# A change to a kernel

A Trainium2 kernel in Tile for eight cores. Each change is traced through the code before it is run; then its result is given, and at the end why.

## The inputs

From the reference program:

~~~python
kernel_name = 'mk_adaln_ffn_d1_seqx_r4_f74301'
_drawn_inputs = setup_float32
def setup_float32(seed: int=0):
    np.random.seed(seed)
    _w = jnp.asarray
    def _rec_inputs():
        import jax
        import jax.numpy as jnp
        _rk = jax.random.key(0)
        x = -1.394e-06 + 0.9999 * jax.random.normal(jax.random.fold_in(_rk, 1), (16, 256, 512), jnp.float32)
        _lenS = 256 - jax.random.randint(jax.random.fold_in(_rk, 7), (16,), 0, max(1, 256 // 4) + 1, jnp.int32)
        _lenS2 = 256 - jax.random.randint(jax.random.fold_in(_rk, 8), (16,), 0, max(1, 256 // 4) + 1, jnp.int32)
        cond_2048 = -0.00499425 + 1.0058 * jax.random.normal(jax.random.fold_in(_rk, 11), (16, 512), jnp.float32)
        return (x, cond_2048)
    x, cond_2048 = _rec_inputs()
    def _L0_cond_setup():
        import jax, jax.numpy as jnp
        import numpy as np
        B, T, D = (16, 128, 512)
        key = jax.random.key(0)
        k0, k1, k2, k3 = jax.random.split(key, 4)
        scale = 1.0 / np.sqrt(D)
        return {'initial_state': jax.random.normal(k0, (B, D), jnp.float32), 'inputs': jax.random.normal(k1, (B, T, D), jnp.float32), 'W_ih': jax.random.normal(k2, (D, 3 * D), jnp.float32) * scale, 'W_hh': jax.random.normal(k3, (D, 3 * D), jnp.float32) * scale, 'b_ih': jnp.zeros((3 * D,), jnp.float32), 'b_hh': jnp.zeros((3 * D,), jnp.float32)}
    _L0_cond_all = _L0_cond_setup()
    _L0_cond_in = {k: v for k, v in _L0_cond_all.items() if k in ('W_ih', 'W_hh', 'b_ih', 'b_hh')}
    del _L0_cond_all
    def _L0_ffn_setup():
        import jax, jax.numpy as jnp
        import numpy as np
        IN_F, OUT_F = (512, 512)
        N_EXPERTS, RANK, TOP_K = (8, 128, 2)
        key = jax.random.key(0)
        k_x, k_r, k_a, k_b = jax.random.split(key, 4)
        hidden_states = jax.random.normal(k_x, (4, 1024, IN_F), dtype=jnp.float32)
        router_w = jax.random.normal(k_r, (IN_F, N_EXPERTS), dtype=jnp.float32) * IN_F ** (-0.5)
        Wa = jax.random.normal(k_a, (N_EXPERTS, IN_F, RANK), dtype=jnp.float32) * IN_F ** (-0.5)
        Wb = jax.random.normal(k_b, (N_EXPERTS, RANK, OUT_F), dtype=jnp.float32) * RANK ** (-0.5)
        return {'hidden_states': hidden_states, 'router_w': router_w, 'Wa': Wa, 'Wb': Wb}
    _L0_ffn_all = _L0_ffn_setup()
    _L0_ffn_in = {k: v for k, v in _L0_ffn_all.items() if k in ('router_w', 'Wa', 'Wb')}
    del _L0_ffn_all
    return {'x': x, 'cond_2048': cond_2048, 'L0_cond_W_ih': _L0_cond_in['W_ih'], 'L0_cond_W_hh': _L0_cond_in['W_hh'], 'L0_cond_b_ih': _L0_cond_in['b_ih'], 'L0_cond_b_hh': _L0_cond_in['b_hh'], 'L0_ffn_router_w': _L0_ffn_in['router_w'], 'L0_ffn_Wa': _L0_ffn_in['Wa'], 'L0_ffn_Wb': _L0_ffn_in['Wb']}
def setup_float32(seed=0):
    import zlib
    import numpy as np
    out = dict(_drawn_inputs(seed))
    spreads = {'L0_cond_b_ih': (0.0, 0.1), 'L0_cond_b_hh': (0.0, 0.1)}
    factors = {}
    for name, (base, spread) in spreads.items():
        noise = np.random.default_rng([zlib.crc32(name.encode()), seed]).standard_normal(out[name].shape)
        drawn = base * np.exp(spread * noise) if base else spread * noise
        out[name] = jnp.asarray(drawn.astype(out[name].dtype))
    for name, factor in factors.items():
        out[name] = (out[name] * factor).astype(out[name].dtype)
    return out
def setup_inputs():
    return {k: jnp.asarray(v).astype(jnp.bfloat16) for k, v in setup_float32(0).items()}
~~~

## The kernel

This version passes the check below. Parts that the changes do not touch are left out, as marked.

~~~python
from concourse import bass, mybir
from concourse.kernels.custom_comms.mesh import tile_mesh_allgather_device
from concourse.libnrt import PhysicalAddress, get_dma_mask_from_physical
from concourse.masks import make_identity
from concourse.replica_groups import logical_to_physical_core_id
BF = mybir.dt.bfloat16
FP = mybir.dt.float16
F32 = mybir.dt.float32
U32 = mybir.dt.uint32
I32 = mybir.dt.int32
ACT = mybir.ActivationFunctionType
ALU = mybir.AluOpType
ENG = mybir.EngineType
L = 8
SWEEPS = 3
FIRST = 6
TOL = 2.0 ** -8
REDO = 30
STEP_PE = "iZ0 iN0 iN1 iZ1 iR1 iR0 Z00 R10 R00 N00 R01 N01 R11 N11 Z01 N10 Z11 Z10".split()
STEP_ACT = "r0 r1 z0 c0 n0 z1 c1 n1".split()
STEP_DVE = "t0 u0 t1 y0 u1 m0 h0 y1 m1 h1".split()
def input_shard_spec():
    b = ("core_a", "core_b", "hbm")
    return {"x": (b, None, None), "cond_2048": (b, None)}
def place(s):
    if s == 7:
        return 3, 0
    if s == 6:
        return 3, 64
    return s // 2, 64 * (s % 2)
def home(s):
    s = (s + 1) % L
    return s // 2, 64 * (s % 2)
def route_to_rank0(arm):
    me = arm.logical % 8
    phys = logical_to_physical_core_id(arm.logical - me, arm.node_id_4)
    root = PhysicalAddress.from_phys(phys, node_id=arm.node_id_4)
    return me, root, get_dma_mask_from_physical(arm.pa.phys, phys)
HOP = {"PA": .2, "PV": .2, "AV": .152, "VA": .128, "VV": .128, "VP": .149, "AG": .18, "GV": .076, "VG": .15, "AS": .1, "SS": 2.0, "SV": 2.2,
       "PP": 0., "AP": .1, "AA": .15, "GP": .15, "GA": .15, "GG": .1}
class Op:
    def __init__(self, eng, dur, fn, main):
        self.eng, self.dur, self.fn, self.main = eng, dur, fn, main
        self.deps, self.users, self.at, self.rank, self.lift = set(), [], None, 0.0, 0.0
    def ready(self, memo):
        t = memo.get(self)
        if t is None:
            t = 0.0
            for d in self.deps:
                e = (d.at if d.at is not None else d.ready(memo)) + d.dur
                t = max(t, e + HOP.get(d.eng + self.eng, .15))
            memo[self] = t
        return t
class Plan:
    def __init__(self):
        self.ops, self.writer, self.readers = [], {}, {}
    def add(self, eng, dur, fn, r=(), w=(), main=False):
        o = Op(eng, dur, fn, main)
        for k in r:
            if k in self.writer:
                o.deps.add(self.writer[k])
            self.readers.setdefault(k, []).append(o)
        for k in w:
            if k in self.writer:
                o.deps.add(self.writer[k])
            o.deps.update(q for q in self.readers.get(k, ()) if q is not o)
            self.writer[k], self.readers[k] = o, []
        for d in o.deps:
            d.users.append(o)
        o.num = len(self.ops)
        self.ops.append(o)
        return o
    def arrival(self, at, key):
        o = self.add("D", 0.0, None, [], [key])
        o.at = at
    def order(self, queues, slack, free):
        for o in reversed(self.ops):
            o.rank = max((u.rank + HOP.get(o.eng + u.eng, .15) for u in o.users), default=0.) + o.dur
        for o in self.ops:
            o.rank += o.lift
        pos = dict.fromkeys("PAVGS", 0)
        free = dict(free)
        miss = {o: sum(d.at is None for d in o.deps) for o in self.ops}
        open_ = {e: {o for o in self.ops if o.eng == e and not o.main and not miss[o]} for e in "PAVGS"}
        done = []
        total = sum(o.eng != "D" for o in self.ops)
        while len(done) < total:
            best = stuck = None
            memo = {}
            for e in "PAVGS":
                q = queues.get(e, ())
                head = q[pos[e]] if pos[e] < len(q) else None
                ht = max(free[e], head.ready(memo)) if head else None
                fill = None
                for o in open_[e]:
                    t = max(free[e], o.ready(memo))
                    key = (max(t, free[e] + .04), -o.rank, o.num)
                    if fill is None or key < fill[0]:
                        fill = (key, t, o)
                if fill and (head is None or fill[1] + fill[2].dur <= ht + slack):
                    c = (fill[1], e, fill[2])
                elif head is not None and not miss[head]:
                    c = (ht, e, head)
                else:
                    if fill and (stuck is None or fill[1] < stuck[0]):
                        stuck = (fill[1], e, fill[2])
                    continue
                if best is None or c[0] < best[0]:
                    best = c
            t, e, o = best or stuck
            o.at = t
            free[e] = t + o.dur
            if o.main:
                pos[e] += 1
            else:
                open_[e].remove(o)
            for u in o.users:
                miss[u] -= 1
                if not miss[u] and not u.main:
                    open_[u.eng].add(u)
            done.append(o)
        done.sort(key=lambda o: (o.at, o.num))
        return done
def kernel(tc, ins, outs):
    nc = tc.nc
    x, cond = ins["x"], ins["cond_2048"]
    out = outs[0]
    with tc.sbuf_pool(name="w", bufs=1) as wp, tc.psum_pool(name="ps", bufs=1) as ps, \
            tc.tile_pool(name="dr", bufs=1, space=bass.MemoryType.DRAM) as dp:
        BK = [ps.tile([128, 512], F32, name=f"B{i}") for i in range(8)]
        X, Y = BK[6], BK[7]
        zeros = wp.tile([128, 512], BF, name="zeros")
        nc.vector.memset(zeros[:], 0.0)
        bias2 = wp.tile([2, 1536], BF, name="bias2")
        xt = [wp.tile([128, 512], BF, name=f"xt{t}") for t in range(4)]
        xf = [wp.tile([128, 512], BF, name=f"xf{t}") for t in range(4)]
        xr = x[:, :, :].rearrange("b (j s) d -> s j b d", s=L)
        def load_x(t):
            for s in range(L):
                tt, off = place(s)
                if tt == t:
                    nc.sync.dma_start(out=xt[t][off:off + 64, :], in_=xr[s])
        wi = [wp.tile([128, 1536], BF, name=f"wi{k}") for k in range(4)]
        wh = [wp.tile([128, 1536], BF, name=f"wh{k}") for k in range(4)]
        def load_w(dst, name, k):
            nc.sync.dma_start(out=dst[k][:], in_=ins[name][128 * k:128 * k + 128, :])
        small = wp.tile([32, 128], BF, name="small")
        rw = wp.tile([128, 4, 8], BF, name="rw")
        wa = wp.tile([128, 8, 4, 128], BF, name="wa")
        wb = wp.tile([128, 8, 512], BF, name="wb")
        for i, n in enumerate(("L0_cond_b_ih", "L0_cond_b_hh")):
            nc.scalar.dma_start(out=bias2[i:i + 1, :], in_=ins[n][:].rearrange("(o m) -> o m", o=1))
        with tc.manual_schedule(engines={ENG.SP}):
# ... lines 154 to 157 left out
            load_w(wi, "L0_cond_W_ih", 2)
            nc.sync.dma_start(out=small[0:8, :], in_=cond[:, :].rearrange("b (k p) -> (b k) p", p=128))
            for i, n in enumerate(("L0_cond_b_ih", "L0_cond_b_hh")):
                nc.sync.dma_start(out=small[8 + 12 * i:20 + 12 * i, :], in_=ins[n][:].rearrange("(m p) -> m p", p=128))
            load_w(wi, "L0_cond_W_ih", 3)
            load_x(3)
            for k in range(4):
                load_w(wh, "L0_cond_W_hh", k)
            load_x(0)
            nc.sync.dma_start(out=rw[:], in_=ins["L0_ffn_router_w"][:, :].rearrange("(k p) e -> p k e", p=128))
            nc.sync.dma_start(out=wa[:], in_=ins["L0_ffn_Wa"][:, :, :].rearrange("e (k p) r -> p e k r", p=128))
            nc.sync.dma_start(out=wb[:], in_=ins["L0_ffn_Wb"][:, :, :].rearrange("e r d -> r e d"))
            for s in (7, 0, 1, 2, 3, 4, 5, 6):
                t, off = home(s)
                nc.sync.dma_start(out=xf[t][off:off + 64, :], in_=xr[s])
        plan = Plan()
        for key, at in ((("x", 1), 3.9), (("b",), 4.2), (("wi", 0), 5.2), (("wi", 1), 6.4), (("x", 2), 6.9), (("wi", 2), 8.0),
                        (("small",), 8.2), (("wi", 3), 9.3), (("x", 3), 9.7), (("wh", 0), 10.9), (("wh", 1), 12.1),
                        (("wh", 2), 13.3), (("wh", 3), 14.5), (("x", 0), 15.0), (("rw",), 15.3), (("wa",), 21.2), (("wb",), 24.5),
                        (("xf", 0), 26.), (("xf", 1), 27.), (("xf", 2), 28.), (("xf", 3), 29.)):
            plan.arrival(at, key)
        ident = wp.tile([128, 128], BF, name="ident")
        make_identity(nc, ident[:])
        ident16 = wp.tile([128, 128], FP, name="ident16")
        nc.vector.tensor_copy(ident16[:], ident[:])
        ones1 = wp.tile([128, 1], BF, name="ones1")
        nc.vector.memset(ones1[:], 1.0)
        row01 = wp.tile([2, 128], BF, name="row01")
        row0 = wp.tile([2, 128], BF, name="row0")
        nc.vector.memset(row01[:], 1.0)
        nc.vector.memset(row0[:], 0.0)
        nc.vector.memset(row0[0:1, :], 1.0)
        neghalf = wp.tile([128, 1], F32, name="neghalf")
        nc.vector.memset(neghalf[:], -0.5)
        iota = wp.tile([128, 8], F32, name="iota")
        for e in range(8):
            nc.gpsimd.memset(iota[:, e:e + 1], float(e))
        cpad = wp.tile([128, 4, 128], FP, name="cpad")
        nc.gpsimd.memset(cpad[:], 0.0)
        for i in range(10):
            nc.tensor.matmul(X[:], zeros[:, 0:128], zeros[:], start=True, stop=True)
        hist = [wp.tile([128, 4, 130], FP, name=f"hist{t}") for t in range(4)]
        last = wp.tile([128, 4, 64], FP, name="last")
        bcol = wp.tile([128, 24], F32, name="bcol")
        brz = wp.tile([128, 8], F32, name="brz")
        bhc = bcol[:, 20:24]
        bhn = wp.tile([128, 4, 64], BF, name="bhn")
        gi = [[wp.tile([128, 4, 128], FP, name=f"gi{t}_{g}") for g in range(3)] for t in range(4)]
        xT = [wp.tile([128, 4, 128], BF, name=f"xT{t}") for t in range(4)]
        def m4(b):
            return b[:].rearrange("p (m n) -> p m n", m=4)
        def bank_key(b):
            return ("RNZ"[b // 2], b % 2) if b < 6 else ("XY"[b - 6], 0)
        def turn(t, b):
            ptb = BK[b][:].bitcast(BF)
            def pe():
                for k in range(4):
                    nc.tensor.transpose(ptb[:, 128 * k:128 * k + 128], xt[t][:, 128 * k:128 * k + 128], ident[:])
            plan.add("P", .264, pe, [("x", t)], [bank_key(b)])
            plan.add("V", .331, lambda: nc.vector.tensor_copy(xT[t][:].rearrange("p k n -> p (k n)"), ptb[:, 0:512]),
                     [bank_key(b)], [("xT", t)])
        def project_bias(g, b):
            pg = m4(BK[b])
            def pe():
                for m in range(4):
                    nc.tensor.matmul(pg[:, m, :], bias2[:, 512 * g + 128 * m:512 * g + 128 * m + 128],
                                     (row0 if g == 2 else row01)[:], start=(m == 0), stop=False, skip_group_check=True)
            plan.add("P", .264, pe, [("b",)], [bank_key(b)])
        def project(t, g, k, b, first=False):
            pg = m4(BK[b])
            def pe():
# ... lines 229 to 232 left out
        def project_out_bias(t, g, b):
            plan.add("V", .602, lambda: nc.vector.tensor_tensor(
                gi[t][g][:], m4(BK[b]), brz[:, 4 * g:4 * g + 4].unsqueeze(2).to_broadcast([128, 4, 128]), ALU.add),
                [bank_key(b), ("brz",)], [("gi", t, g)])
        def project_out(t, g, b, eng):
            f = nc.scalar.copy if eng == "A" else nc.vector.tensor_copy
            plan.add(eng, .478 if eng == "A" else .6, lambda: f(gi[t][g][:], m4(BK[b])), [bank_key(b)], [("gi", t, g)])
        HS = [slice(0, 2), slice(2, 4)]
        def state(s):
            t, off = home(s)
            off += 2 if t == 0 else 0
            return hist[t][:, :, off:off + 64]
        sc = {}
        def scan_gates(t, banks):
            for nm in ("r", "z", "c", "u", "n", "v"):
                sc[nm, t] = wp.tile([128, 4, 128], FP, name=f"sc{nm}{t}")
            S = lambda nm, h: sc[nm, t][:, HS[h], :]
            P = [m4(BK[b]) for b in banks]
            K = [bank_key(b) for b in banks]
# ... lines 252 to 255 left out
                    plan.add("V", .263, lambda m=m: nc.vector.scalar_tensor_tensor(
                        sc["u", t][:, m, :], sc["r", t][:, m, :], bcol[:, 20 + m:21 + m], P[2][:, m, :], ALU.mult, ALU.add),
                        [k("r"), K[2], ("bhc",)], [k("u") + (m,)])
# ... lines 259 to 263 left out
                plan.add("V", .135, lambda h=h: nc.vector.tensor_scalar(S("c", h), S("z", h), -1.0, 1.0, ALU.mult, ALU.add),
                         [k("z")], [k("c")])
                plan.add("V", .202, lambda h=h: nc.vector.tensor_mul(S("v", h), S("c", h), S("n", h)), [k("c"), k("n")], [k("v")])
        G1, G2, G3 = (0, 1, 2), (3, 4, 5), (6, 7, 0)
        turn(1, 6)
        for G in (G1, G2):
# ... lines 270 to 272 left out
        for t, G in ((1, G1), (2, G2)):
# ... lines 274 to 278 left out
            plan.add("P", .066, lambda: nc.tensor.transpose(pstb[:, 0:32], small[:], ident[0:32, 0:32]), [("small",)], [("X", 0)])
            plan.add("V", .07, lambda: nc.vector.tensor_copy(bcol[:], pstb[:, 8:32]), [("X", 0)], [("bhc",)])
            plan.add("V", .073, lambda: nc.vector.tensor_copy(hist[0][:, :, 0:2], pstb[:, 0:8].rearrange("p (b k) -> p k b", b=2)),
                     [("X", 0)], [("h0",)])
            plan.add("V", .2, lambda: nc.vector.tensor_copy(bhn[:], bhc.unsqueeze(2).to_broadcast([128, 4, 64])), [("bhc",)], [("bhn",)])
            plan.add("V", .07, lambda: nc.vector.tensor_add(brz[:], bcol[:, 0:8], bcol[:, 12:20]), [("bhc",)], [("brz",)])
# ... lines 285 to 290 left out
        for h in range(2):
            cur, ck = sc["v", 1][:, HS[h], 0:64], ("v", 1, h, "sc")
            for s in range(3, FIRST):
                t, off = place(s)
                p = wp.tile([128, 2, 64], FP, name=f"scp{s}{h}")
                k = lambda nm: (nm, t, h, "sc")
                new = state(s)[:, HS[h], :]
                plan.add("V", .135, lambda p=p, cur=cur, t=t, off=off, h=h: nc.vector.tensor_mul(
                    p[:], sc["z", t][:, HS[h], off:off + 64], cur), [k("z"), ck], [("p", s, h)])
                plan.add("V", .135, lambda p=p, new=new, t=t, off=off, h=h: nc.vector.tensor_add(
                    new, p[:], sc["v", t][:, HS[h], off:off + 64]), [k("v"), ("p", s, h)], [("h", s, h)])
# ... lines 302 to 304 left out
        def project_all(t, banks):
            for g, b in zip((2, 1, 0), banks):
                if g == 2:
                    project_bias(g, b)
                for k in range(4):
                    project(t, g, k, b, g < 2 and k == 0)
                if g == 2:
                    project_out(t, g, b, "A")
                else:
                    project_out_bias(t, g, b)
        project_all(3, G3)
        tmp = [{(nm, h): wp.tile([128, 2, 64], FP, name=f"{nm}{h}{i}") for nm in "rzctnuymh" for h in range(2)}
# ... lines 317 to 319 left out
        GI = {"R": 0, "Z": 1, "N": 2}
        def step(plan, i, s):
            T = tmp[i % 2]
            tt, off = place(s)
            before = hist[0][:, :, 0:64] if s == 0 else state(s - 1)
            hk = [("h", (s - 1) % L, q) for q in range(2)]
            nk = [("h", s, q) for q in range(2)]
            ops = {}
            def add(name, eng, dur, fn, r, w):
                ops[name] = plan.add(eng, dur, fn, r, w, main=True)
            def inject(name, g, h):
                rhs = bhn[:, HS[h], :] if g == "N" else gi[tt][GI[g]][:, HS[h], off:off + 64]
                add(name, "P", .066, lambda: nc.tensor.matmul(gate[g, h], ident[:], rhs, start=True, stop=False,
                                                              skip_group_check=True),
                    [("bhn",)] if g == "N" else [("gi", tt, GI[g])], [(g, h)])
            def group(name, g, h, kh):
                def fn():
                    for m in range(2):
                        for k in (2 * kh, 2 * kh + 1):
                            c0 = 512 * GI[g] + 128 * (2 * h + m)
                            nc.tensor.matmul(gate[g, h][:, m, :], wh[k][:, c0:c0 + 128], before[:, k, :],
                                             start=False, stop=False, skip_group_check=True)
                add(name, "P", .132, fn, [hk[kh], ("wh", 2 * kh), ("wh", 2 * kh + 1)] + ([("h0",)] if s == 0 else []), [(g, h)])
            def tt_(name, op, eng, dur, o, a, b, r, w):
                e = nc.gpsimd if eng == "G" else nc.vector
                add(name, eng, dur, lambda: e.tensor_tensor(o, a, b, op), r, w)
            for name in STEP_PE:
                if name[0] == "i":
                    inject(name, name[1], int(name[2]))
                else:
                    group(name, name[0], int(name[1]), int(name[2]))
            for h in range(2):
                q = str(h)
                k = lambda n: (n, h, i % 2)
                old = before[:, HS[h], :]
                new = state(s)[:, HS[h], :]
                def act(name, src, func, dur, r, scale=1.0):
                    o = T[name[0], h][:]
                    add(name, "A", dur, lambda: nc.scalar.activation(o, src, func, scale=scale), r, [k(name[0])])
                act("r" + q, gate["R", h], ACT.Sigmoid, .158, [("R", h)])
                act("z" + q, gate["Z", h], ACT.Sigmoid, .158, [("Z", h)])
                if "c" + q in STEP_ACT:
                    act("c" + q, gate["Z", h], ACT.Sigmoid, .158, [("Z", h)], scale=-1.0)
                else:
                    add("c" + q, "V", .102, lambda h=h: nc.vector.tensor_scalar(T["c", h][:], T["z", h][:], -1.0, 1.0, ALU.mult, ALU.add),
                        [k("z")], [k("c")])
                tt_("t" + q, ALU.mult, "V", .202, T["t", h][:], T["r", h][:], gate["N", h], [k("r"), ("N", h)], [k("t")])
                tt_("u" + q, ALU.add, "V", .135, T["u", h][:], T["t", h][:], gi[tt][2][:, HS[h], off:off + 64],
                    [k("t"), ("gi", tt, 2)], [k("u")])
                act("n" + q, T["u", h][:], ACT.Tanh, .2, [k("u")])
                tt_("y" + q, ALU.mult, "V" if "y" + q in STEP_DVE else "G", .135 if "y" + q in STEP_DVE else .383,
                    T["y", h][:], T["z", h][:], old, [k("z"), hk[h]], [k("y")])
                tt_("m" + q, ALU.mult, "V", .135, T["m", h][:], T["c", h][:], T["n", h][:], [k("c"), k("n")], [k("m")])
                tt_("h" + q, ALU.add, "V", .135, new, T["m", h][:], T["y", h][:], [k("m"), k("y")], [nk[h]])
            return ops
        gc = {nm: wp.tile([128, 4, 64], FP, name=f"g{nm}") for nm in "rzctunym"}
        def check_step(plan):
            tt, off = place(7)
            P = {"R": BK[4][:, 0:256], "Z": BK[4][:, 256:512], "N": BK[5][:, 0:256]}
            P = {g: v.rearrange("p (m n) -> p m n", m=4) for g, v in P.items()}
            K = {"R": bank_key(4), "Z": bank_key(4), "N": bank_key(5)}
            before, old = state(6), [("h", 6, q) for q in range(2)]
            for g in "RZN":
                def f(g=g):
                    rhs = bhn[:] if g == "N" else gi[tt][GI[g]][:, :, off:off + 64]
                    nc.tensor.matmul(P[g], ident[:], rhs, start=(g != "Z"), stop=False, skip_group_check=True)
                plan.add("P", .132, f, [("bhn",)] if g == "N" else [("gi", tt, GI[g])], [K[g]])
            for g in "RNZ":
                for m in range(4):
                    def f(g=g, m=m):
                        c0 = 512 * GI[g] + 128 * m
                        for k in range(4):
                            nc.tensor.matmul(P[g][:, m, :], wh[k][:, c0:c0 + 128], before[:, k, :],
                                             start=False, stop=False, skip_group_check=True)
                    plan.add("P", .132, f, old, [K[g]])
            T = {nm: t[:] for nm, t in gc.items()}
            for nm, g, sc_ in (("r", "R", 1.0), ("z", "Z", 1.0), ("c", "Z", -1.0)):
                plan.add("A", .264, lambda nm=nm, g=g, sc_=sc_: nc.scalar.activation(T[nm], P[g], ACT.Sigmoid, scale=sc_),
                         [K[g]], [("gc", nm)])
            def tt_(o, a, b, op, dur, r, w):
                plan.add("V", dur, lambda: nc.vector.tensor_tensor(o, a, b, op), r, w)
            tt_(T["t"], T["r"], P["N"], ALU.mult, .33, [("gc", "r"), K["N"]], [("gc", "t")])
            tt_(T["u"], T["t"], gi[tt][2][:, :, off:off + 64], ALU.add, .2, [("gc", "t"), ("gi", tt, 2)], [("gc", "u")])
            plan.add("A", .3, lambda: nc.scalar.activation(T["n"], T["u"], ACT.Tanh), [("gc", "u")], [("gc", "n")])
            tt_(T["y"], T["z"], before, ALU.mult, .2, [("gc", "z")] + old, [("gc", "y")])
            tt_(T["m"], T["c"], T["n"], ALU.mult, .2, [("gc", "c"), ("gc", "n")], [("gc", "m")])
            tt_(last[:], T["m"], T["y"], ALU.add, .2, [("gc", "m"), ("gc", "y")], ["last"])
        every = wp.tile([128, 8, 4, 512], BF, name="every")
        mine = every[:, 0]
        copy = wp.tile([128, 4, 512], BF, name="copy")
        orr = out[:, :, :].rearrange("(r b) (j s) d -> s j b r d", b=2, s=L)
        class Ffn:
            def __init__(self, t):
                self.t = t
                self.h = hist[t][:, :, 2:130] if t == 0 else hist[t][:, :, 0:128]
                self.slots = [s for s in range(L) if home(s)[0] == t]
                def tl(name, shape, dt):
                    return wp.tile(shape, dt, name=f"{name}_{t}")
                self.hsq = tl("hsq", [128, 4, 128], BF)
                self.ls = tl("ls", [128, 9], F32)
                self.rin = tl("rin", [128, 1], F32)
                self.mx = tl("mx", [128, 8], F32)
                self.ix = tl("ix", [128, 8], U32)
                self.ixf = tl("ixf", [128, 2], F32)
                self.df = tl("df", [128, 1], F32)
                self.ww = tl("ww", [128, 2], F32)
                self.c1 = tl("c1", [128, 8], F32)
                self.c2 = tl("c2", [128, 8], F32)
                self.cT = tl("cT", [8, 128], FP)
                self.dr = dp.tile([8, 128], FP, name=f"dr_{t}")
                self.bs = tl("bs", [128, 8, 128], FP)
                self.V = tl("V", [128, 8, 128], BF)
            def adder(self, plan):
                t = self.t
                def add(eng, dur, fn, r, w):
                    plan.add(eng, dur, fn, [(a, t) if isinstance(a, str) else a for a in r],
                             [(a, t) if isinstance(a, str) else a for a in w])
                return add, nc.vector, t, self.h, lambda q: [("h", s, q) for s in self.slots]
            def route(self, plan, bank):
                add, V, t, H, hk = self.adder(plan)
                F0, B = BK[bank], bank_key(bank)
                for q in range(2):
                    add("V", .202, lambda q=q: V.tensor_mul(self.hsq[:, HS[q], :], H[:, HS[q], :], H[:, HS[q], :]),
                        hk(q), [("hsq", t, q)])
                lg = F0
                for q in range(2):
                    def f(q=q):
                        for k in (2 * q, 2 * q + 1):
                            nc.tensor.matmul(lg[:, 0:8], H[:, k, :], rw[:, k, :], start=(k == 0), stop=False, skip_group_check=True)
                    add("P", .066, f, hk(q) + [("rw",)], [B])
                for q in range(2):
                    def f(q=q):
                        for k in (2 * q, 2 * q + 1):
                            nc.tensor.matmul(lg[:, 8:9], self.hsq[:, k, :], ones1[:], start=False, stop=(k == 3), skip_group_check=True)
                    add("P", .066, f, [("hsq", t, q)], [B])
                add("V", .074, lambda: V.tensor_copy(self.ls[:], lg[:, 0:9]), [B], ["ls"])
                add("V", .069, lambda: V.tensor_scalar_max(self.rin[:], self.ls[:, 8:9], 1e-24), ["ls"], ["rin"])
                add("G", .505, lambda: nc.gpsimd.tensor_tensor(self.rin[:], self.rin[:], neghalf[:], ALU.pow), ["rin"], ["rin"])
                self.pow = plan.ops[-1]
                add("V", .077, lambda: V.max(self.mx[:], self.ls[:, 0:8]), ["ls"], ["mx"])
                add("V", .077, lambda: V.max_index(self.ix[:], self.mx[:], self.ls[:, 0:8]), ["ls", "mx"], ["ix"])
                add("V", .07, lambda: V.tensor_copy(self.ixf[:], self.ix[:, 0:2]), ["ix"], ["ixf"])
                add("V", .13, lambda: V.scalar_tensor_tensor(self.df[:], self.mx[:, 0:1], self.mx[:, 1:2], self.rin[:],
                                                             ALU.subtract, ALU.mult), ["mx", "rin"], ["df"])
                add("A", .094, lambda: nc.scalar.activation(self.ww[:, 0:1], self.df[:], ACT.Sigmoid), ["df"], ["w0"])
                add("A", .094, lambda: nc.scalar.activation(self.ww[:, 1:2], self.df[:], ACT.Sigmoid, scale=-1.0), ["df"], ["w1"])
                add("V", .194, lambda: V.tensor_scalar(self.c1[:], iota[:], self.ixf[:, 0:1], self.ww[:, 0:1],
                                                       ALU.is_equal, ALU.mult), ["ixf", "w0"], ["c1"])
                add("V", .194, lambda: V.tensor_scalar(self.c2[:], iota[:], self.ixf[:, 1:2], self.ww[:, 1:2],
                                                       ALU.is_equal, ALU.mult), ["ixf", "w1"], ["c2"])
                add("V", .077, lambda: V.tensor_add(cpad[:, t, 0:8], self.c1[:], self.c2[:]), ["c1", "c2"], ["cp"])
                pcb = F0[:].bitcast(FP)
                add("P", .066, lambda: nc.tensor.transpose(pcb[:, 0:128], cpad[:, t, :], ident16[:]), ["cp"], [B])
                add("A", .158, lambda: nc.scalar.copy(self.cT[:], pcb[0:8, 0:128]), [B], ["cT"])
                add("S", .56, lambda: nc.sync.dma_start(out=self.dr[:, :], in_=self.cT[:]), ["cT"], ["dr"])
                add("S", .56, lambda: nc.sync.dma_start(
                    out=self.bs[:].rearrange("p e n -> p (e n)"),
                    in_=self.dr[:, :].rearrange("e n -> (e n)").partition_broadcast(128)), ["dr"], ["bs"])
                self.routed = plan.ops[-1]
            def experts(self, plan, ub, ob):
                add, V, t, H, hk = self.adder(plan)
                for q in range(2):
                    U, uk = m4(BK[ub[q]]), bank_key(ub[q])
                    for e in range(4):
                        def f(e=e, U=U, q=q):
                            for k in range(4):
                                nc.tensor.matmul(U[:, e, :], wa[:, 4 * q + e, k, :], H[:, k, :], start=(e == 0 and k == 0),
                                                 stop=(e == 3 and k == 3), skip_group_check=True)
                        add("P", .264, f, hk(0) + hk(1) + [("wa",)], [uk])
                    for i in range(0, 4, 2):
                        j = 4 * q + i
                        add("V", .335, lambda i=i, j=j, U=U: V.tensor_mul(self.V[:, j:j + 2, :], U[:, i:i + 2, :], self.bs[:, j:j + 2, :]),
                            [uk, "bs"], [("V", t, j)])
                self.end = []
                n = 512 // len(ob)
                for i, b in enumerate(ob):
                    O, ok = BK[b][:, 0:n], bank_key(b)
                    for e in range(8):
                        add("P", .262 / len(ob), lambda e=e, i=i, O=O: nc.tensor.matmul(
                            O, self.V[:, e, :], wb[:, e, n * i:n * i + n], start=(e == 0), stop=(e == 7)),
                            [("V", t, e - e % 2), ("wb",)], [ok])
                    for c in range(0, n, 256):
                        d = slice(n * i + c, n * i + c + 256)
                        add("V", .335, lambda c=c, d=d, O=O: V.tensor_add(mine[:, t, d], O[:, c:c + 256], xf[t][:, d]),
                            [ok, ("xf", t)], [("mine", t, d.start)])
                    self.end.append(plan.ops[-1])
        dd = wp.tile([128, 4, 64], FP, name="dd")
        dm = wp.tile([128, 2], FP, name="dm")
        dms = wp.tile([128, 8, 2], FP, name="dms")
        dx = wp.tile([128, 1], FP, name="dx")
        fm = wp.tile([1, 8], F32, name="fm")
        fl = wp.tile([1, 1], I32, name="fl")
        def plan_check():
            V = nc.vector
            plan.add("V", .2, lambda: V.tensor_sub(dd[:], last[:], state(7)),
                     ["last"] + [("h", 7, q) for q in range(2)], ["dd"])
            plan.add("V", .33, lambda: V.tensor_reduce(dm[:, 0:1], dd[:], mybir.AxisListType.XY, ALU.max, apply_absolute_value=True),
                     ["dd"], ["dm"])
            plan.add("V", .07, lambda: V.tensor_copy(dm[:, 1:2], dm[:, 0:1]), ["dm"], ["dm2"])
            return plan.ops[-1]
        def any_differs():
            nc.vector.tensor_reduce(dx[:], dms[:], mybir.AxisListType.XY, ALU.max)
            nc.tensor.matmul(BK[0][0:1, 0:128], dx[:], ident16[:], start=True, stop=True)
            nc.vector.max(fm[:], BK[0][0:1, 0:128])
            nc.vector.tensor_scalar(fl[:], fm[:, 0:1], TOL, None, ALU.is_gt)
            return nc.values_load(fl[0:1, 0:1], min_val=0, max_val=1)
        def send(cc, sem, t, c0, c1):
            for arm in tc.SwitchCoreId([ENG.Pool, ENG.SP]):
                me, root, mask = route_to_rank0(arm)
                if me:
                    cc.remote_dma(every[:, me, t, c0:c1], every[:, 0, t, c0:c1], remote_sem=cc.sems[sem], pid=root.pnc,
                                  routing_id=root.rid, dma_engine_mask=mask)
                else:
                    total = 0
                    for r in range(1, 8):
                        p = logical_to_physical_core_id(arm.logical + r, arm.node_id_4)
                        total += bin(get_dma_mask_from_physical(p, arm.pa.phys)).count("1")
                    if sem == 0:
                        cc.wait_entry_barrier(synchronizes=[every[:, 1:8]])
                    cc.wait_inc(cc.sems[sem], total, acquire=[every[:, 1:8, t, c0:c1]])
                    for s in range(L):
                        tt, off = home(s)
                        if tt == t:
                            for b in range(2):
                                nc.sync.dma_start(out=orr[s][:, b, :, c0:c1], in_=every[off + b:off + 64:2, :, t, c0:c1])
        queues = {"P": [], "A": [], "V": [], "G": []}
        def queue(ops):
            for e, names in (("P", STEP_PE), ("A", STEP_ACT), ("V", STEP_DVE)):
                queues[e] += [ops[n] for n in names]
            queues["G"] += [o for o in ops.values() if o.eng == "G"]
        seq = [(False, s) for s in range(FIRST, L)]
        for w in range(SWEEPS):
            seq += [(w == SWEEPS - 1, s) for s in range(L)]
        turn(0, 6)
        project_all(0, (7, 6, 7))
        first_ffn = len(plan.ops)
        ffn = [Ffn(t) for t in range(4)]
        for i, (final, s) in enumerate(seq[:-1]):
            queue(step(plan, i, s))
        skip = set()
        def lifted(by, f, *a):
            n = len(plan.ops)
            f(*a)
            for o in plan.ops[n:]:
                o.lift = by
        lifted(110, ffn[0].route, plan, 6)
        lifted(100, ffn[0].experts, plan, (7, 6), (7,))
        lifted(110, ffn[1].route, plan, 6)
        lifted(110, ffn[2].route, plan, 6)
        lifted(110, ffn[3].route, plan, 0)
        lifted(60, ffn[1].experts, plan, (6, 1), (7,))
        lifted(40, ffn[2].experts, plan, (2, 3), (6,))
        n = len(plan.ops)
        lifted(30, check_step, plan)
        lifted(30, plan_check)
        check = plan.ops[-1]
        skip.update(plan.ops[n:])
        ffn[3].experts(plan, (0, 1), (2,))
        order = plan.order(queues, .03, {"P": 4.9, "A": 4.7, "V": 2.5, "G": 2.5, "S": 20.})
        with tc.collective(replica_groups=[list(range(8))], shared_outs=[every[:, 1:8], dms[:]], sems=5) as cc:
            with tc.manual_schedule(engines={ENG.PE, ENG.Activation, ENG.DVE, ENG.Pool, ENG.SP}):
                def flags():
                    cc.remote_dma_broadcast_einops(dms[:], dm[:], remote_sem=cc.sems[4], repeat="R p f -> S p R f")
                jobs = [({ffn[t].end[0], ffn[3].pow, ffn[3].routed}, lambda t=t: send(cc, t, t, 0, 512)) for t in range(4)]
                jobs.append(({check, ffn[3].pow}, flags))
                jobs.append(({check, ffn[3].end[0]}, lambda: cc.wait_inc(cc.sems[4], 16, acquire=[dms[:]])))
                seen = set()
                for o in order:
                    o.fn()
                    seen.add(o)
                    for j in [j for j in jobs if j[0] <= seen]:
                        jobs.remove(j)
                        j[1]()
                flag = any_differs()
        with tc.If(flag > 0):
            nc.vector.tensor_copy(state(7), last[:])
            with tc.For_i(0, REDO, 1):
                for s in range(L):
                    p2 = Plan()
                    step(p2, s, s)
                    for o in p2.ops:
                        o.fn()
            for o in plan.ops[first_ffn:]:
                if not o.main and o not in skip:
                    o.fn()
            nc.vector.tensor_copy(copy[:], mine)
            tile_mesh_allgather_device(tc, every[:].rearrange("p r t d -> p r (t d)"), copy[:].rearrange("p t d -> p (t d)"),
                                       "R p f -> S p R f", replica_groups=[list(range(8))])
            for s in range(L):
                t, off = home(s)
                for b in range(2):
                    nc.sync.dma_start(out=orr[s][:, b, :, :], in_=every[off + b:off + 64:2, :, t, :])
~~~

## The check

Each version is built for the chip and then run in the instruction-level simulator with its race detector on. The run must end, and the outputs must be finite and agree with the reference within bounds. A version can fail by a data race, a semaphore race, a deadlock, NaN or inf, wrong values, a read of memory that it has not written, or a refusal by the build. The simulator fills memory that was never written with NaN and refuses most reads of bytes that still belong to an earlier tile. Tile gives a tile its slot at its first write; tiles of one tag take their slots in the order in which the code first writes them, while other ready work may be reordered; a deadlock over slots is found when the kernel is built.

## Change 1, to the kernel above

~~~diff
--- before.py
+++ after.py
@@ -36,7 +36,7 @@
     phys = logical_to_physical_core_id(arm.logical - me, arm.node_id_4)
     root = PhysicalAddress.from_phys(phys, node_id=arm.node_id_4)
     return me, root, get_dma_mask_from_physical(arm.pa.phys, phys)
-HOP = {"PA": .2, "PV": .2, "AV": .152, "VA": .128, "VV": .128, "VP": .149, "AG": .18, "GV": .076, "VG": .15, "AS": .1, "SS": 2.0, "SV": 2.2,
+HOP = {"PA": .2, "PV": .2, "AV": .152, "VA": .128, "VV": .128, "VP": .149, "AG": .18, "GV": .076, "VG": .15, "AS": .1, "SS": 1.55, "SV": 2.4,
        "PP": 0., "AP": .1, "AA": .15, "GP": .15, "GA": .15, "GG": .1}
 class Op:
     def __init__(self, eng, dur, fn, main):
@@ -133,7 +133,7 @@
         nc.vector.memset(zeros[:], 0.0)
         bias2 = wp.tile([2, 1536], BF, name="bias2")
         xt = [wp.tile([128, 512], BF, name=f"xt{t}") for t in range(4)]
-        xf = [wp.tile([128, 512], BF, name=f"xf{t}") for t in range(4)]
+        xf = wp.tile([128, 4, 512], BF, name="xf")
         xr = x[:, :, :].rearrange("b (j s) d -> s j b d", s=L)
         def load_x(t):
             for s in range(L):
@@ -169,7 +169,7 @@
             nc.sync.dma_start(out=wb[:], in_=ins["L0_ffn_Wb"][:, :, :].rearrange("e r d -> r e d"))
             for s in (7, 0, 1, 2, 3, 4, 5, 6):
                 t, off = home(s)
-                nc.sync.dma_start(out=xf[t][off:off + 64, :], in_=xr[s])
+                nc.sync.dma_start(out=xf[off:off + 64, t, :], in_=xr[s])
         plan = Plan()
         for key, at in ((("x", 1), 3.9), (("b",), 4.2), (("wi", 0), 5.2), (("wi", 1), 6.4), (("x", 2), 6.9), (("wi", 2), 8.0),
                         (("small",), 8.2), (("wi", 3), 9.3), (("x", 3), 9.7), (("wh", 0), 10.9), (("wh", 1), 12.1),
@@ -192,7 +192,7 @@
         iota = wp.tile([128, 8], F32, name="iota")
         for e in range(8):
             nc.gpsimd.memset(iota[:, e:e + 1], float(e))
-        cpad = wp.tile([128, 4, 128], FP, name="cpad")
+        cpad = wp.tile([128, 5, 128], FP, name="cpad")
         nc.gpsimd.memset(cpad[:], 0.0)
         for i in range(10):
             nc.tensor.matmul(X[:], zeros[:, 0:128], zeros[:], start=True, stop=True)
@@ -373,17 +373,16 @@
                 tt_("h" + q, ALU.add, "V", .135, new, T["m", h][:], T["y", h][:], [k("m"), k("y")], [nk[h]])
             return ops
         gc = {nm: wp.tile([128, 4, 64], FP, name=f"g{nm}") for nm in "rzctunym"}
-        def check_step(plan):
-            tt, off = place(7)
+        def whole_step(plan, gates, before, new, r=(), w=()):
             P = {"R": BK[4][:, 0:256], "Z": BK[4][:, 256:512], "N": BK[5][:, 0:256]}
             P = {g: v.rearrange("p (m n) -> p m n", m=4) for g, v in P.items()}
             K = {"R": bank_key(4), "Z": bank_key(4), "N": bank_key(5)}
-            before, old = state(6), [("h", 6, q) for q in range(2)]
+            r = list(r)
             for g in "RZN":
                 def f(g=g):
-                    rhs = bhn[:] if g == "N" else gi[tt][GI[g]][:, :, off:off + 64]
-                    nc.tensor.matmul(P[g], ident[:], rhs, start=(g != "Z"), stop=False, skip_group_check=True)
-                plan.add("P", .132, f, [("bhn",)] if g == "N" else [("gi", tt, GI[g])], [K[g]])
+                    nc.tensor.matmul(P[g], ident[:], bhn[:] if g == "N" else gates[GI[g]], start=(g != "Z"), stop=False,
+                                     skip_group_check=True)
+                plan.add("P", .132, f, [], [K[g]])
             for g in "RNZ":
                 for m in range(4):
                     def f(g=g, m=m):
@@ -391,7 +390,7 @@
                         for k in range(4):
                             nc.tensor.matmul(P[g][:, m, :], wh[k][:, c0:c0 + 128], before[:, k, :],
                                              start=False, stop=False, skip_group_check=True)
-                    plan.add("P", .132, f, old, [K[g]])
+                    plan.add("P", .132, f, r, [K[g]])
             T = {nm: t[:] for nm, t in gc.items()}
             for nm, g, sc_ in (("r", "R", 1.0), ("z", "Z", 1.0), ("c", "Z", -1.0)):
                 plan.add("A", .264, lambda nm=nm, g=g, sc_=sc_: nc.scalar.activation(T[nm], P[g], ACT.Sigmoid, scale=sc_),
@@ -399,19 +398,23 @@
             def tt_(o, a, b, op, dur, r, w):
                 plan.add("V", dur, lambda: nc.vector.tensor_tensor(o, a, b, op), r, w)
             tt_(T["t"], T["r"], P["N"], ALU.mult, .33, [("gc", "r"), K["N"]], [("gc", "t")])
-            tt_(T["u"], T["t"], gi[tt][2][:, :, off:off + 64], ALU.add, .2, [("gc", "t"), ("gi", tt, 2)], [("gc", "u")])
+            tt_(T["u"], T["t"], gates[2], ALU.add, .2, [("gc", "t")], [("gc", "u")])
             plan.add("A", .3, lambda: nc.scalar.activation(T["n"], T["u"], ACT.Tanh), [("gc", "u")], [("gc", "n")])
-            tt_(T["y"], T["z"], before, ALU.mult, .2, [("gc", "z")] + old, [("gc", "y")])
+            tt_(T["y"], T["z"], before, ALU.mult, .2, [("gc", "z")] + r, [("gc", "y")])
             tt_(T["m"], T["c"], T["n"], ALU.mult, .2, [("gc", "c"), ("gc", "n")], [("gc", "m")])
-            tt_(last[:], T["m"], T["y"], ALU.add, .2, [("gc", "m"), ("gc", "y")], ["last"])
+            tt_(new, T["m"], T["y"], ALU.add, .2, [("gc", "m"), ("gc", "y")], w)
+        def gates_of(s):
+            tt, off = place(s)
+            return [gi[tt][g][:, :, off:off + 64] for g in range(3)]
+        def check_step(plan):
+            whole_step(plan, gates_of(7), state(6), last[:], [("h", 6, q) for q in range(2)], ["last"])
         every = wp.tile([128, 8, 4, 512], BF, name="every")
         mine = every[:, 0]
         copy = wp.tile([128, 4, 512], BF, name="copy")
         orr = out[:, :, :].rearrange("(r b) (j s) d -> s j b r d", b=2, s=L)
         class Ffn:
-            def __init__(self, t):
-                self.t = t
-                self.h = hist[t][:, :, 2:130] if t == 0 else hist[t][:, :, 0:128]
+            def __init__(self, t, h, x, y):
+                self.t, self.h, self.x, self.y = t, h, x, y
                 self.slots = [s for s in range(L) if home(s)[0] == t]
                 def tl(name, shape, dt):
                     return wp.tile(shape, dt, name=f"{name}_{t}")
@@ -428,6 +431,7 @@
                 self.cT = tl("cT", [8, 128], FP)
                 self.dr = dp.tile([8, 128], FP, name=f"dr_{t}")
                 self.bs = tl("bs", [128, 8, 128], FP)
+                self.us = tl("us", [128, 8, 128], FP)
                 self.V = tl("V", [128, 8, 128], BF)
             def adder(self, plan):
                 t = self.t
@@ -471,8 +475,8 @@
                 pcb = F0[:].bitcast(FP)
                 add("P", .066, lambda: nc.tensor.transpose(pcb[:, 0:128], cpad[:, t, :], ident16[:]), ["cp"], [B])
                 add("A", .158, lambda: nc.scalar.copy(self.cT[:], pcb[0:8, 0:128]), [B], ["cT"])
-                add("S", .56, lambda: nc.sync.dma_start(out=self.dr[:, :], in_=self.cT[:]), ["cT"], ["dr"])
-                add("S", .56, lambda: nc.sync.dma_start(
+                add("S", .38, lambda: nc.sync.dma_start(out=self.dr[:, :], in_=self.cT[:]), ["cT"], ["dr"])
+                add("S", .38, lambda: nc.sync.dma_start(
                     out=self.bs[:].rearrange("p e n -> p (e n)"),
                     in_=self.dr[:, :].rearrange("e n -> (e n)").partition_broadcast(128)), ["dr"], ["bs"])
                 self.routed = plan.ops[-1]
@@ -481,15 +485,18 @@
                 for q in range(2):
                     U, uk = m4(BK[ub[q]]), bank_key(ub[q])
                     for e in range(4):
-                        def f(e=e, U=U, q=q):
-                            for k in range(4):
-                                nc.tensor.matmul(U[:, e, :], wa[:, 4 * q + e, k, :], H[:, k, :], start=(e == 0 and k == 0),
-                                                 stop=(e == 3 and k == 3), skip_group_check=True)
-                        add("P", .264, f, hk(0) + hk(1) + [("wa",)], [uk])
+                        for kh in range(2):
+                            def f(e=e, U=U, q=q, kh=kh):
+                                for k in (2 * kh, 2 * kh + 1):
+                                    nc.tensor.matmul(U[:, e, :], wa[:, 4 * q + e, k, :], H[:, k, :], start=(e == 0 and k == 0),
+                                                     stop=(e == 3 and k == 3), skip_group_check=True)
+                            add("P", .132, f, hk(kh) + [("wa",)], [uk])
                     for i in range(0, 4, 2):
                         j = 4 * q + i
-                        add("V", .335, lambda i=i, j=j, U=U: V.tensor_mul(self.V[:, j:j + 2, :], U[:, i:i + 2, :], self.bs[:, j:j + 2, :]),
-                            [uk, "bs"], [("V", t, j)])
+                        add("A", .264, lambda i=i, j=j, U=U: nc.scalar.copy(self.us[:, j:j + 2, :], U[:, i:i + 2, :]),
+                            [uk], [("us", t, j)])
+                        add("V", .202, lambda j=j: V.tensor_mul(self.V[:, j:j + 2, :], self.us[:, j:j + 2, :], self.bs[:, j:j + 2, :]),
+                            [("us", t, j), "bs"], [("V", t, j)])
                 self.end = []
                 n = 512 // len(ob)
                 for i, b in enumerate(ob):
@@ -500,7 +507,7 @@
                             [("V", t, e - e % 2), ("wb",)], [ok])
                     for c in range(0, n, 256):
                         d = slice(n * i + c, n * i + c + 256)
-                        add("V", .335, lambda c=c, d=d, O=O: V.tensor_add(mine[:, t, d], O[:, c:c + 256], xf[t][:, d]),
+                        add("V", .335, lambda c=c, d=d, O=O: V.tensor_add(self.y[:, d], O[:, c:c + 256], self.x[:, d]),
                             [ok, ("xf", t)], [("mine", t, d.start)])
                     self.end.append(plan.ops[-1])
         dd = wp.tile([128, 4, 64], FP, name="dd")
@@ -552,36 +559,32 @@
             seq += [(w == SWEEPS - 1, s) for s in range(L)]
         turn(0, 6)
         project_all(0, (7, 6, 7))
-        first_ffn = len(plan.ops)
-        ffn = [Ffn(t) for t in range(4)]
+        ffn = [Ffn(t, hist[t][:, :, 2:130] if t == 0 else hist[t][:, :, 0:128], xf[:, t, :], mine[:, t, :]) for t in range(4)]
         for i, (final, s) in enumerate(seq[:-1]):
             queue(step(plan, i, s))
-        skip = set()
         def lifted(by, f, *a):
             n = len(plan.ops)
             f(*a)
             for o in plan.ops[n:]:
                 o.lift = by
         lifted(110, ffn[0].route, plan, 6)
-        lifted(100, ffn[0].experts, plan, (7, 6), (7,))
+        lifted(100, ffn[0].experts, plan, (7, 7), (2,))
         lifted(110, ffn[1].route, plan, 6)
         lifted(110, ffn[2].route, plan, 6)
         lifted(110, ffn[3].route, plan, 0)
-        lifted(60, ffn[1].experts, plan, (6, 1), (7,))
-        lifted(40, ffn[2].experts, plan, (2, 3), (6,))
-        n = len(plan.ops)
-        lifted(30, check_step, plan)
-        lifted(30, plan_check)
+        lifted(60, ffn[1].experts, plan, (7, 7), (3,))
+        lifted(40, ffn[2].experts, plan, (7, 6), (2,))
+        check_step(plan)
+        plan_check()
         check = plan.ops[-1]
-        skip.update(plan.ops[n:])
-        ffn[3].experts(plan, (0, 1), (2,))
-        order = plan.order(queues, .03, {"P": 4.9, "A": 4.7, "V": 2.5, "G": 2.5, "S": 20.})
+        lifted(30, ffn[3].experts, plan, (1, 0), (3,))
+        order = plan.order(queues, .05, {"P": 4.9, "A": 4.7, "V": 2.5, "G": 2.5, "S": 20.})
         with tc.collective(replica_groups=[list(range(8))], shared_outs=[every[:, 1:8], dms[:]], sems=5) as cc:
             with tc.manual_schedule(engines={ENG.PE, ENG.Activation, ENG.DVE, ENG.Pool, ENG.SP}):
                 def flags():
                     cc.remote_dma_broadcast_einops(dms[:], dm[:], remote_sem=cc.sems[4], repeat="R p f -> S p R f")
-                jobs = [({ffn[t].end[0], ffn[3].pow, ffn[3].routed}, lambda t=t: send(cc, t, t, 0, 512)) for t in range(4)]
-                jobs.append(({check, ffn[3].pow}, flags))
+                jobs = [({ffn[t].end[0], *(f.pow for f in ffn), *(f.routed for f in ffn)}, lambda t=t: send(cc, t, t, 0, 512)) for t in range(4)]
+                jobs.append(({check, ffn[3].end[0]}, flags))
                 jobs.append(({check, ffn[3].end[0]}, lambda: cc.wait_inc(cc.sems[4], 16, acquire=[dms[:]])))
                 seen = set()
                 for o in order:
@@ -592,17 +595,45 @@
                         j[1]()
                 flag = any_differs()
         with tc.If(flag > 0):
-            nc.vector.tensor_copy(state(7), last[:])
+            V = nc.vector
+            gl = wp.tile([128, L, 3, 4, 64], FP, name="gl")
+            hl = wp.tile([128, L, 4, 64], FP, name="hl")
+            gn = wp.tile([128, 3, 4, 64], FP, name="gn")
+            cur = wp.tile([128, 4, 64], FP, name="cur")
+            new = wp.tile([128, 4, 64], FP, name="new")
+            ht = wp.tile([128, 4, 4, 128], FP, name="ht")
+            hn = wp.tile([128, 4, 128], FP, name="hn")
+            xn = wp.tile([128, 512], BF, name="xn")
+            yn = wp.tile([128, 512], BF, name="yn")
+            def run(p):
+                for o in p.ops:
+                    o.fn()
+            for s in range(L):
+                for g in range(3):
+                    V.tensor_copy(gl[:, s, g], gates_of(s)[g])
+            V.tensor_copy(state(7), last[:])
             with tc.For_i(0, REDO, 1):
-                for s in range(L):
+                V.tensor_copy(cur[:], hist[0][:, :, 0:64])
+                with tc.For_i(0, L, 1) as s:
+                    V.tensor_copy(gn[:], gl[:, bass.ds(s, 1)].rearrange("p o g k n -> p (o g) k n"))
                     p2 = Plan()
-                    step(p2, s, s)
-                    for o in p2.ops:
-                        o.fn()
-            for o in plan.ops[first_ffn:]:
-                if not o.main and o not in skip:
-                    o.fn()
-            nc.vector.tensor_copy(copy[:], mine)
+                    whole_step(p2, [gn[:, g] for g in range(3)], cur[:], new[:])
+                    run(p2)
+                    V.tensor_copy(cur[:], new[:])
+                    V.tensor_copy(hl[:, bass.ds(s, 1)].rearrange("p o k n -> p (o k) n"), new[:])
+                V.tensor_copy(state(7), hl[:, 7])
+            for s in range(L):
+                t, off = home(s)
+                V.tensor_copy(ht[:, t, :, off:off + 64], hl[:, s])
+            again = Ffn(4, hn[:], xn[:], yn[:])
+            with tc.For_i(0, 4, 1) as t:
+                V.tensor_copy(hn[:], ht[:, bass.ds(t, 1)].rearrange("p o k n -> p (o k) n"))
+                V.tensor_copy(xn[:], xf[:, bass.ds(t, 1)].rearrange("p o d -> p (o d)"))
+                p2 = Plan()
+                again.route(p2, 0)
+                again.experts(p2, (1, 2), (3,))
+                run(p2)
+                V.tensor_copy(copy[:, bass.ds(t, 1)].rearrange("p o d -> p (o d)"), yn[:])
             tile_mesh_allgather_device(tc, every[:].rearrange("p r t d -> p r (t d)"), copy[:].rearrange("p t d -> p (t d)"),
                                        "R p f -> S p R f", replica_groups=[list(range(8))])
             for s in range(L):
~~~

### Trace

1. The hunks in order.
- HOP: the SS and SV planner estimates change.
- `xf`: four tiles become one [128,4,512] tile, and its loads index `t`.
- `cpad`: five slots instead of four.
- `check_step` becomes `whole_step(plan, gates, before, new, r, w)` on banks 4 and 5, using the `gc` tiles; planner keys for `gi` and `bhn` go. `gates_of` is new.
- `Ffn`: takes `h, x, y`; gains `us` [128,8,128] fp16.
- `route`: only DMA duration estimates change.
- `experts`: U matmuls split by `kh`; ScalarE copies U to `us`; VectorE multiplies `us` by `bs`; the result goes to `self.y`.
- Planning: expert banks become (7,7)/(2), (7,7)/(3), (7,6)/(2), (1,0)/(3); slack becomes .05.
- `jobs`: sends need every `pow` and `routed`; flags need `check` and `ffn[3].end[0]`.

2. `xf`. `home(7)` is (0,0), `home(0)` is (0,64), `home(6)` is (3,64). The eight loads cover both halves of slots 0 to 3. The readers outside the fallback use `self.x = xf[:, t, :]`, which is [128,512]. Every byte read by the residual add is loaded, and Tile tracks the real dependence. Sound.

3. `whole_step`: can an injection now be placed before `gi[3]` is written? Its planner reads are `[]`, but it writes `K[g]`. `bank_key(4)` is ("Z",0) and `bank_key(5)` is ("Z",1), the same keys as the Z gates of `step`. All steps of `seq[:-1]` are added first, so the injections depend on the last step (s = 6) and its sigmoid readers. The first queued step is also s = 6, and it reads all three `gi[3]` tiles. The recurrence chains from there to the last step, so `gi[3]` and `bhn` exist by then. The dropped keys cost nothing.

4. Accumulation bits in banks 4 and 5. R has `start=True` and clears bank 4; Z has `start=False` on other columns and overwrites clear bits; N starts bank 5. R and Z share one key, which keeps the order. This agrees with the Trainium skill's PSUM page: one first matmul per bank, with the later group on disjoint columns.

5. `experts`. For q = 0: e = 0, kh = 0 does k = 0,1 with start at k = 0; kh = 1 does k = 2,3; e = 1 writes fresh columns whose bits are clear; e = 3, k = 3 stops. With `ub=(7,7)`, q = 1 starts by clearing bank 7. Are the q = 0 values already out? The two copies read key ("Y",0), so the q = 1 matmuls depend on them in the plan, and Tile orders the real accesses. `HS[kh]` covers k = 2kh and 2kh+1, so `hk(kh)` is the right half. `us` is written for j = 0, 2, 4, 6, two slots each, before each multiply. ScalarE reading PSUM and writing fp16 in SBUF is legal by the PSUM page. Magnitudes are modest, since the state is bounded by tanh blending.

6. Banks 2 and 3 as outputs: can they overwrite live N gates? The keys are ("N",0) and ("N",1), whose last writers and readers belong to the last step, so these matmuls follow. `ffn[2]` reuses bank 2 after the adds of `ffn[0]` read it; `ffn[3]` reuses bank 3 likewise. Banks 1 and 0 are R gates, also finished. `any_differs` uses bank 0 after all planned operations.

7. `jobs`. A send needs all `routed`, so no routing DMA can sit behind rank 0's wait on SP. If several sends become ready together, list order puts t = 0 first, with its `wait_entry_barrier`. Could flags close a cycle? Flags and their wait become ready together, with flags listed first. After `ffn[3].end[0]`, send 3 is earlier in the list if ready at once. Rank 0 may delay flags for send 3's data, but the other ranks send that data before waiting on `sems[4]`. No cycle. `dm` columns 0 and 1 are both written before `check` is seen.

8. Fallback indexing. `gl[:, s, g]` gets [128,4,64] for all s = 0..7, g = 0..2. Each redo trip loads `cur` from `hist[0][:, :, 0:64]` (two initial columns plus the first 62 of `state(7)`). Inner trips s = 0, 1, ..., 7 write `new`, then `cur` and `hl[:, s]`; `state(7)` then takes `hl[:, 7]`. `ht` receives s = 7 at (0,0), s = 0 at (0,64), s = 6 at (3,64): all eight halves. `Ffn(4)` uses `cpad[:, 4, :]`, zeroed by the memset, and columns 0:8 are rewritten on each trip. `slots` is empty for t = 4, but `run` issues in program order and Tile sees the accesses. Values are right.

9. Space, in bytes per partition. Everything up to `brz` and `bhn` is about 61344. `gi` 12288, `xT` 4096, scan tiles 12288 + 1536, `tmp` 9216, `gc` 4096, `every` 32768, `copy` 4096. Five `Ffn` of 7744 make 38720; small tiles 672. Subtotal 181120. The fallback tiles add 12288 + 4096 + 1536 + 512 + 512 + 4096 + 3·1024 = 26112. Total 207232, against about 208 KiB = 212992 by the SBUF page. It fits by about 5.6 KiB on the printed tiles.

10. New names: do any repeat an old one in pool `wp`, which has `bufs=1`? `gl`, `hl`, `cur`, `new`, `ht`, `hn`, `xn`, `yn` and the `_4` names are fresh. `gn` is not. `gc = {nm: wp.tile([128, 4, 64], FP, name=f"g{nm}") for nm in "rzctunym"}` already makes a tile named `gn` at nm = "n". The new line is `gn = wp.tile([128, 3, 4, 64], FP, name="gn")`.

11. Does a repeated name share a slot? Tiles of one tag share `bufs` slots. The four `wh` tiles come from one expression in this pool and are all live through every step, so tags cannot be taken from the assigned variable alone if this pool rotates; the `name=` must then serve as the tag. Under that reading both `gn` tiles share a single slot.

12. Following that slot. The old `gn` is first written by the Tanh of `check_step`. The new `gn` is first written by `V.tensor_copy(gn[:], gl[...])` in the inner loop. The same trip then runs `whole_step`, where `nc.scalar.activation(T["n"], T["u"], ACT.Tanh)` writes the old tile and the `m` multiply reads it. The old tile is released only after its last accessor, that multiply. The multiply follows the Tanh, which follows `u`, which reads `gates[2] = gn[:, 2]`, which needs the new tile's first write. That write waits for the old tile's release: a cycle. It exists at build time, whether or not `flag` is ever set.

13. Weighing. The expert banks, send order, fallback indices and space hold on the printed lines. The one defect found is the shared name `gn` in a one-slot pool, whose release and first write wait for each other. It would be met first, when the build assigns slots. The uncertainty is whether this pool derives tags from names; if it gave every call its own bytes, the version would be expected to pass. The forecast is a slot deadlock found by the build.

Verdict before the run: it deadlocks (chance of passing: 36 in 100).

### Result

The version deadlocked.

~~~text
concourse.bass_interp.DeadlockException: Deadlock detected!
Tile gn_5993 (needed by I-6050, InstTensorCopy from kernel.py::618) is waiting for a slot of tag 'gn' (without tag= or offset=, a tile's tag is its name) of pool 'w' (bufs=1); all of that tag's slots are held by gn_285.
If the tiles on a line above must be live at the same time, raise bufs= for their tag or give some of them another tag.
Core 0, ins I-6051, InstMatmult from kernel.py::383 deadlocked waiting for instruction I-6050, InstTensorCopy from kernel.py::618 to complete in instruction I-6051
Core 0, ins I-6052, InstMatmult from kernel.py::383 deadlocked waiting for instruction I-6050, InstTensorCopy from kernel.py::618 to complete in instruction I-6052
Core 0, ins I-6052, InstMatmult from kernel.py::383 deadlocked waiting for instruction I-6051, InstMatmult from kernel.py::383 to start in instruction I-6052
Core 0, ins I-6054, InstMatmult from kernel.py::391 deadlocked waiting for instruction I-6051, InstMatmult from kernel.py::383 to start in instruction I-6054
Core 0, ins I-6054, InstMatmult from kernel.py::391 deadlocked waiting for instruction I-6052, InstMatmult from kernel.py::383 to start in instruction I-6054
Core 0, ins I-6055, InstMatmult from kernel.py::391 deadlocked waiting for instruction I-6054, InstMatmult from kernel.py::391 to start in instruction I-6055
Core 0, ins I-6056, InstMatmult from kernel.py::391 deadlocked waiting for instruction I-6055, InstMatmult from /opt
~~~

## Trying a fix

Step 12 already found this fault: gn_5993, needed by the `V.tensor_copy(gn[:], ...)` of I-6050, waits for the only slot of tag 'gn' in pool 'w', held by gn_285, the `gc` tile. Both must live at once, so the new tile needs a name of its own.

~~~diff
--- before.py
+++ after.py
@@ -599,5 +599,5 @@
             gl = wp.tile([128, L, 3, 4, 64], FP, name="gl")
             hl = wp.tile([128, L, 4, 64], FP, name="hl")
-            gn = wp.tile([128, 3, 4, 64], FP, name="gn")
+            gn = wp.tile([128, 3, 4, 64], FP, name="gates_now")
             cur = wp.tile([128, 4, 64], FP, name="cur")
             new = wp.tile([128, 4, 64], FP, name="new")
~~~

The name gates_now occurs nowhere else on the printed lines, so the copy no longer waits for the old `gn`, and the loop body is unchanged. The total of 207232 bytes in step 9 already counts both tiles, below about 208 KiB. What remains is a fault behind the deadlock, in the dynamic slices, the fifth Ffn or the planned order, or a clash of names on a left-out line. A pass is likelier than not. Chance of passing: 77 in 100.

The patched version passed the check.

The run confirms that a name of its own for the new tile removes the deadlock and that the version fits and builds; it was not run on a chip. The patch cures the fault: both tiles get their own bytes, no order is added, and no part of the change or overlap is given up. Whether the check took the fallback branch is not printed, so its values are not shown.

## Why change 1 failed

The rule that decides the case is printed in the message: "without tag= or offset=, a tile's tag is its name". With `bufs=1`, a repeated name in pool `w` means one slot, whatever the two shapes are. Before the change, `gc` held the only printed tile of that name, and the redo loop called `step`, which does not touch the `gc` tiles.

On a chip. The build stops while the instructions are being ordered, so no program exists and nothing reaches a chip.

The trace in hindsight. The forecast was right, and steps 10 to 12 decided it. Step 11 inferred the tag rule from the `wh` tiles and left it conditional; the message settles it.

In step 7 the clause that rank 0 may delay flags for the data of send 3 is wrong: `cc.wait_inc` as called here executes nothing and holds no engine; later accesses of the acquired part of `every`, first of all the stores on `nc.sync`, wait for the count. Its conclusion that there is no cycle stands.

Step 9 adds up as written: 181120 plus 26112 is 207232, which is about 5,600 bytes under about 212,800; its first figure is only given as "about". The patched version, which differs only in the name, bears out the conclusions of steps 7 and 9, no cycle and a fit in SBUF, as far as the simulator's check goes. The fallback values of step 8 are not shown by any message.

To carry over. When a change adds a tile with a `name=`, and neither `tag=` nor `offset=`, to a `bufs=1` pool, compare that name with every name already made there, including those built by f-strings over letters. If the older tile is still used by work that depends on the newer one, the shared slot becomes a cycle.
